# A change to a kernel

A Trainium2 kernel in Tile. Each change is traced through the code before it is run; then its result is given, and at the end why.

## The inputs

The reference program's inputs, by name, type and shape:

~~~text
L0_attn_src: float32 [4, 1024, 128]
L0_attn_ln1_g: float32 [128]
L0_attn_ln1_b: float32 [128]
L0_attn_ln2_g: float32 [128]
L0_attn_ln2_b: float32 [128]
L0_attn_W1: float32 [128, 512]
L0_attn_b1: float32 [512]
L0_attn_W2: float32 [512, 128]
L0_attn_b2: float32 [128]
L0_ffn_gate_w: float32 [8, 128]
L0_ffn_w1: float32 [8, 512, 128]
L0_ffn_b1: float32 [8, 512]
L0_ffn_w2: float32 [8, 128, 512]
L0_ffn_b2: float32 [8, 128]
L0_ffn_sw1: float32 [512, 128]
L0_ffn_sb1: float32 [512]
L0_ffn_sw2: float32 [128, 512]
L0_ffn_sb2: float32 [128]
L0_c: float32 [4, 128]
L0_wmod: float32 [128, 768]
~~~

## The kernel

This version passes the check below. Parts that the changes do not touch are left out, as marked.

~~~python
from contextlib import ExitStack
import concourse.bass as bass
import concourse.tile as tile
from concourse import mybir
from concourse._compat import with_exitstack
# ... lines 6 to 11 stand in the diff
P = 128
D = 128
B, S = 4, 1024
H, DH = 16, 8
W = 32
QT_N = 64
F = 512
# ... lines 19 to 24 stand in the diff
EPS = 1e-5
MASKED = -1e9
@with_exitstack
def adaln_layer(
    ctx: ExitStack,
    tc: tile.TileContext,
    x,
    ln1_g,
    ln1_b,
    ln2_g,
    ln2_b,
    ffw1,
    ffb1,
# ... lines 38 to 46 stand in the diff
    out,
):
    nc = tc.nc
    cp = ctx.enter_context(tc.tile_pool(name="const", bufs=1))
    def const(name, shape, dtype=F32):
        return cp.tile(shape, dtype, tag=name, name=name)
    one = ctx.enter_context(tc.tile_pool(name="one", bufs=1))
    two = ctx.enter_context(tc.tile_pool(name="two", bufs=2))
    small = ctx.enter_context(tc.tile_pool(name="small", bufs=3))
    xr = const("xr", [P, NT, D])
    x_v = x.rearrange("b (t p) d -> b p t d", p=P)
    out_v = out.rearrange("b (t p) d -> b p t d", p=P)
    def load_x(b, half):
        t0 = b * TPB + half * BT
        nc.sync.dma_start(xr[:, t0 : t0 + BT, :], x_v[b][:, half * BT : (half + 1) * BT, :])
    ct = const("ct", [P, B])
    nc.sync.dma_start(ct, c_t)
    load_x(0, 0)
    wm = two.tile([P, 6 * D], F32, tag="ex", name="wm", bufs=3)
    nc.sync.dma_start(wm, wmod)
    load_x(0, 1)
    col = lambda v: v.rearrange("(d one) -> d one", one=1)
    g1t = const("g1t", [P, 1])
    nc.sync.dma_start(g1t, col(ln1_g))
    b1t = const("b1t", [P, 1])
    nc.sync.dma_start(b1t, col(ln1_b))
    gb2 = const("gb2", [B, 2, D])
    nc.sync.dma_start(gb2[:, 0, :], ln2_g.partition_broadcast(B))
    nc.sync.dma_start(gb2[:, 1, :], ln2_b.partition_broadcast(B))
    g1 = const("g1", [P, D])
    nc.sync.dma_start(g1, ln1_g.partition_broadcast(P))
    b1f = const("b1f", [P, D])
    nc.sync.dma_start(b1f, ln1_b.partition_broadcast(P))
    fb2 = const("fb2", [P, D])
    nc.sync.dma_start(fb2, ffb2.partition_broadcast(P))
    f1 = const("f1", [P, F])
    nc.sync.dma_start(f1, ffw1)
    f2 = const("f2", [P, NF, D])
    nc.sync.dma_start(f2, ffw2.rearrange("(c p) d -> p c d", p=P))
    fb1 = const("fb1", [P, NF])
    nc.sync.dma_start(fb1, ffb1)
    gate = const("gate", [P, E])
    nc.sync.dma_start(gate, gate_t)
# ... lines 90 to 104 stand in the diff
        [P, 512], F32, tag="shared", name="shared_bank"
    )
# ... lines 107 to 113 stand in the diff
        return pss.tile(shape or [P, 512], F32, tag="bank", name=name)
    def bcast(v, n=BT):
        return v.unsqueeze(1).to_broadcast([P, n, D])
    sc = const("sc", [P, B])
    nc.scalar.activation(sc, ct, AF.Silu)
    ident = const("ident", [P, P])
    make_identity(nc, ident)
    nhalf = const("nhalf", [P, BT])
    nc.gpsimd.memset(nhalf, -0.5)
    identb = const("identb", [P, P], BF16)
    nc.vector.tensor_copy(identb, ident)
    blk = const("blk", [P, 4])
    nc.vector.tensor_reduce(
        blk, ident.rearrange("p (g j d) -> p j g d", j=4, d=DH), AX.XY, ALU.max
    )
    RQ = QT_N + 3 * H
    seed = const("seed", [RQ, 3, P], BF16)
    shifts = [const(f"shift{v}", [RQ, H, P], BF16) for v in range(3)]
    starts_of = (0, -W, -2 * W)
    def make_seed():
        nc.gpsimd.memset(seed, 0.0)
        for part in range(3):
            nc.gpsimd.affine_select(
                out=seed[QT_N:RQ, 0, 0:H], in_=seed[QT_N:RQ, 0, 0:H], pattern=[[-1, H]],
                compare_op=ALU.not_equal, fill=1.0, base=-H * part, channel_multiplier=1,
            )
        for v, d in enumerate(starts_of):
            rows = seed[0:QT_N, v, :]
            for sign in (1, -1):
                nc.gpsimd.affine_select(
                    out=rows, in_=rows, pattern=[[sign, P]], compare_op=ALU.is_ge,
                    fill=MASKED, base=W + sign * d, channel_multiplier=-sign,
                )
    def spread_seed(v, copy):
        rows = seed[0:QT_N, v, :].unsqueeze(1).to_broadcast([QT_N, H, P])
        heads_rows = seed[QT_N:RQ, 0, 0:H].unsqueeze(2).to_broadcast([3 * H, H, P])
        copy(shifts[v][0:QT_N, :, :], rows)
        copy(shifts[v][QT_N:RQ, :, :], heads_rows)
    masks = [const(f"maskl{v}", [P, 2, QT_N], BF16) for v in range(3)]
    def make_mask(v):
        ml = masks[v]
        nc.gpsimd.memset(ml, 0.0)
        for qi, d in enumerate(((0, -W), (-W, -W), (-W, -2 * W))[v]):
            for sign in (1, -1):
                nc.gpsimd.affine_select(
                    out=ml[:, qi, :], in_=ml[:, qi, :], pattern=[[-sign, QT_N]],
                    compare_op=ALU.is_ge, fill=MASKED, base=W + sign * d, channel_multiplier=sign,
                )
    v9s = [const(f"v9{i}", [P, TPB, H, DH + 1]) for i in range(2)]
    we = const("we", [P, NT, E + 1])
# ... lines 164 to 169 stand in the diff
    spread_seed(0, nc.scalar.copy)
    stats = {}
    def measure(src, tag):
        st = small.tile([P, BT, 6], F32, tag="st", name=f"st_{tag}")
        mv = small.tile([P, BT, 2], F32, tag="mv", name=f"mv_{tag}")
        rs = small.tile([P, BT], F32, tag="rs", name=f"rs_{tag}")
        for t in range(BT):
            nc.vector.bn_stats(st[:, t, :], src[:, t, :])
        for t in range(BT):
            nc.vector.bn_aggr(mv[:, t, :], st[:, t, :])
        nc.gpsimd.tensor_scalar(rs, mv[:, :, 1], EPS, None, ALU.add)
        nc.gpsimd.tensor_tensor(rs, rs, nhalf, ALU.pow)
        stats[tag] = mv, rs
    def apply(dst, src, tag):
        mv, rs = stats.pop(tag)
        for t in range(BT):
# ... lines 186 to 193 stand in the diff
    modt = const("modt", [P, 4, B])
    mod = const("mod", [P, B, 5, D])
    early = one.tile([P, NF * BT * P], F32, tag="hf", name="early")[0:B, :]
    raw = early[:, 0 : 6 * D].rearrange("b (a d) -> b a d", d=D)
    rows = early[:, 6 * D : 11 * D].rearrange("b (a d) -> b a d", d=D)
    pick = early[:, 11 * D : 15 * D].rearrange("b (a d) -> b a d", d=D)
    signs = one.tile([P, BT * P], F32, tag="x1t", name="signs")[0:B, :]
    signs = signs.rearrange("b (s a d) -> b s a d", s=2, d=D)
    def modulation_columns():
        pm = bank("pmt")
        for k, a in enumerate((0, 1, 3, 4)):
            nc.tensor.matmul(
                pm[:, k * B : (k + 1) * B], lhsT=wm[:, a * D : (a + 1) * D], rhs=sc,
                start=True, stop=True,
            )
        pm = pm[:, 0 : 4 * B].rearrange("p (k b) -> p k b", b=B)
        nc.vector.tensor_copy(modt, pm)
        for k in (1, 3):
            nc.vector.tensor_scalar(modt[:, k, :], modt[:, k, :], 1.0, None, ALU.add)
    def modulation_rows():
        for half in range(2):
            pm = bank(f"pmr{half}")[0:B, 0 : 3 * D]
            nc.tensor.matmul(
                pm, lhsT=sc, rhs=wm[:, half * 3 * D : (half + 1) * 3 * D], start=True, stop=True
            )
            nc.scalar.copy(raw[:, 3 * half : 3 * half + 3, :].rearrange("b a d -> b (a d)"), pm)
# ... lines 220 to 222 left out
        nc.vector.tensor_scalar(neg, g, 0.0, None, ALU.is_lt)
        nc.vector.scalar_tensor_tensor(pos, g, 0.25, pos, ALU.max, ALU.mult)
        nc.vector.scalar_tensor_tensor(neg, g, -0.25, neg, ALU.min, ALU.mult)
        nc.vector.tensor_tensor(pos, pos, neg, ALU.add)
        nc.vector.tensor_scalar(rows[:, 0, :], raw[:, 1, :], 1.0, None, ALU.add)
        nc.vector.tensor_copy(rows[:, 1, :], raw[:, 0, :])
        for k in range(2):
            nc.vector.tensor_tensor(rows[:, 2 + k, :], pos[:, 0, :], gb2[:, k, :], ALU.mult)
        nc.vector.tensor_copy(rows[:, 4, :], pos[:, 1, :])
        nc.vector.tensor_copy(pick, ident[0:B, 0:B].unsqueeze(2).to_broadcast([B, B, P]))
    def modulation_spread(b):
        for k0, n in ((0, 3), (3, 2)):
            pm = bank(f"pms{b}_{k0}")[:, 0 : n * D]
            nc.tensor.matmul(
                pm, lhsT=pick[:, b, :], rhs=rows[:, k0 : k0 + n, :].rearrange("b a d -> b (a d)"),
                start=True, stop=True,
            )
            nc.scalar.copy(mod[:, b, k0 : k0 + n, :].rearrange("p a d -> p (a d)"), pm)
    heads = {}
    normed = {}
    def half_of(b, half):
        t0 = b * TPB + half * BT
        return xr[:, t0 : t0 + BT, :]
    def measure_x(b, half):
        measure(half_of(b, half), f"a{b}_{half}")
    def apply_x(b, half):
        if (b, half) == (0, 1):
            n4 = two.tile([P, BT, D], F32, tag="y", name="n4_0_1")
        else:
            n4 = one.tile([P, BT, D], F32, tag="n4", name=f"n4_{b}_{half}")
        apply(n4, half_of(b, half), f"a{b}_{half}")
        normed[b, half] = n4
    def keys(b, half):
        if half == 0:
            heads[b] = (
                two.tile([P, S], F32, tag="kt", name=f"kt{b}"),
                two.tile([P, 4, S], F32, tag="ks", name=f"ks{b}"),
                two.tile([P, 2 * TPB - 2, H, DH + 1], F32, tag="win", name=f"win{b}"),
            )
        kt, ks, _ = heads[b]
        cols = slice(half * BT * P, (half + 1) * BT * P)
        turned(
            kt[:, cols], normed[b, half], modt[:, 1, b : b + 1], modt[:, 0, b : b + 1],
            f"pk{b}_{half}",
        )
    def spread_keys(b, half, j):
        kt, ks, _ = heads[b]
        cols = slice(half * BT * P, (half + 1) * BT * P)
        if j < 2:
            nc.vector.tensor_scalar(ks[:, j, cols], kt[:, cols], blk[:, j : j + 1], None, ALU.mult)
        else:
            nc.scalar.activation(ks[:, j, cols], kt[:, cols], AF.Copy, scale=blk[:, j : j + 1])
    def make_v(b, half):
        n4 = normed.pop((b, half))
        v9 = v9s[b % 2]
        split = lambda v: v.rearrange("p t (h d) -> p t h d", d=DH)
        nc.gpsimd.tensor_tensor(n4, n4, bcast(mod[:, b, 0, :]), ALU.mult)
        nc.gpsimd.tensor_tensor(
            v9[:, half * BT : (half + 1) * BT, :, 0:DH], split(n4), split(bcast(mod[:, b, 1, :])),
            ALU.add,
        )
        if half:
            wins = heads[b][2].rearrange("p (t i) h d -> p i t (h d)", i=2)
            vf = v9.rearrange("p t h d -> p t (h d)")
            n = TPB - 1
            nc.sync.dma_start(wins[0 : P - W, 0, :, :], vf[W:P, 0:n, :])
            nc.sync.dma_start(wins[P - W : P, 0, :, :], vf[0:W, 1:TPB, :])
            nc.sync.dma_start(wins[0:W, 1, :, :], vf[P - W : P, 0:n, :])
            nc.sync.dma_start(wins[W:P, 1, :, :], vf[0 : P - W, 1:TPB, :])
    def window(t, qi):
        return min(max(t * P + qi * QT_N - W, 0), S - P)
    def variant(t):
        return 0 if t == 0 else 2 if t == TPB - 1 else 1
    nms, nqs, exps, pos = {}, {}, {}, {}
    def scores(i):
        b, t = divmod(i, TPB)
        kt, ks, _ = heads[b]
        nm = small.tile([P, H], F32, tag="nm", name=f"nm{i}")
        ps = [psb.tile([P, 2, 4, P], F32, tag="big", name=f"s_{i}_{gp}") for gp in range(2)]
        for g in range(4):
            nc.tensor.matmul(
                ps[g // 2][:, g % 2, :, :],
                lhsT=masks[variant(t)].rearrange("p a q -> p (a q)"),
                rhs=identb.unsqueeze(1).to_broadcast([P, 4, P]),
                start=True, stop=False, skip_group_check=True,
            )
        for qi in range(2):
            q0, k0 = t * P + qi * QT_N, window(t, qi)
            for g in range(4):
                rows = slice(32 * g, 32 * (g + 1))
                nc.tensor.matmul(
                    ps[g // 2][qi * QT_N : (qi + 1) * QT_N, g % 2, :, :],
                    lhsT=kt[rows, q0 : q0 + QT_N], rhs=ks[rows, :, k0 : k0 + P],
                    start=False, stop=True, skip_group_check=True,
                )
        for gp in range(2):
            nc.vector.tensor_reduce(
                nm[:, 8 * gp : 8 * gp + 8].rearrange("p (g j) -> p g j", g=2),
                ps[gp], AX.X, ALU.max, negate=True,
            )
        parts = npads[i % 2][:, QT_N:RQ].rearrange("p (s h) -> p s h", s=3)
        rest = small.tile([P, H], F32, tag="rest", name=f"rest{i}")
# ... lines 325 to 328 left out
    def maxima(i):
        pq = shared_bank[0:RQ, 320 + 64 * (i % 2) : 384 + 64 * (i % 2)].bitcast(BF16)
        nc.tensor.transpose(pq, npads[i % 2], identb)
        nqs[i] = two.tile([RQ, P], BF16, tag="nq", name=f"nq{i}")
        nc.scalar.copy(nqs[i], pq)
    def exponentials(i):
        b, t = divmod(i, TPB)
        kt, ks, _ = heads[b]
        nq = nqs.pop(i)
        ps = [psb.tile([P, 2, 4, 2, QT_N], F32, tag="big", name=f"st_{i}_{gp}") for gp in range(2)]
        for h in range(H):
            g, j = divmod(h, 4)
# ... lines 341 to 354 left out
        for qi in range(2):
            q0, k0 = t * P + qi * QT_N, window(t, qi)
            for g in range(4):
                rows = slice(32 * g, 32 * (g + 1))
                nc.tensor.matmul(
                    ps[g // 2][:, g % 2, :, qi, :],
                    lhsT=kt[rows, k0 : k0 + P], rhs=ks[rows, :, q0 : q0 + QT_N],
# ... lines 362 to 364 left out
    def evaluate(i, gp):
        ex = two.tile([P, 2, 4, 2, QT_N], F32, tag="ex", name=f"ex_{i}_{gp}", bufs=3)
        nc.scalar.activation(ex, exps[i][gp], AF.Exp)
        exps[i, gp] = ex
    blocks = {}
    def values(i, quarter):
        b, t = divmod(i, TPB)
        _, _, win = heads[b]
        v9 = v9s[b % 2]
        if quarter == 0:
            pos[i] = shared_bank[:, 160 * (i % 2) : 160 * (i % 2) + H * (DH + 1)].rearrange(
# ... lines 376 to 378 left out
        gp, g2 = divmod(quarter, 2)
        for j in range(4):
            h = 4 * quarter + j
            for qi in range(2):
                w = 2 * t + qi
                edge = w == 0 or w == 2 * TPB - 1
                v = v9[:, t, h, :] if edge else win[:, w - 1, h, :]
# ... lines 386 to 388 left out
                    start=True, stop=True, skip_group_check=True,
                )
        if quarter < 3:
            return
        if i % BT == 0:
            blocks[i // BT] = two.tile([P, BT, D], F32, tag="y", name=f"y{i // BT}")
        y = blocks[i // BT][:, i % BT, :].rearrange("p (h d) -> p h d", d=DH)
        rd = small.tile([P, H], F32, tag="rd", name=f"rd{i}")
        nc.vector.reciprocal(rd, o[:, :, DH])
        nc.vector.tensor_tensor(y, o[:, :, 0:DH], rd.unsqueeze(2).to_broadcast([P, H, DH]), ALU.mult)
        nc.gpsimd.tensor_tensor(y, y, v9[:, t, :, 0:DH], ALU.add)
    kept = {}
    def x_of(m):
        return xr[:, m * BT : (m + 1) * BT, :]
    def mod_of(m, k):
        return mod[:, m * BT // TPB, k, :]
    def measure_y(m):
        measure(blocks[m], f"b{m}")
    def apply_y(m):
# ... lines 408 to 417 stand in the diff
        hf = one.tile([P, NF, BT * P], F32, tag="hf", name=f"hf_{m}")
        kept[m] = x1, x1t, hf
    def widen(m, c):
        x1, x1t, hf = kept[m]
# ... lines 422 to 427 stand in the diff
        for t in range(BT):
            for c in range(NF):
                nc.tensor.matmul(
                    pg[:, t, :], lhsT=hf[:, c, t * P : (t + 1) * P], rhs=f2[:, c, :],
                    start=c == 0, stop=c == NF - 1,
                )
        kept[m] = x1, pg
    def add_ff(m):
        x1, pg = kept[m]
        nc.vector.tensor_tensor(x1, x1, pg, ALU.add)
    def measure_ff(m):
        measure(kept[m][0], f"c{m}")
    def apply_ff(m):
        x1, _ = kept[m]
        apply(x1, x1, f"c{m}")
        nc.gpsimd.tensor_tensor(x1, x1, bcast(mod_of(m, 2)), ALU.mult)
    def add_x(m):
        nc.vector.tensor_tensor(x_of(m), x_of(m), kept[m][0], ALU.add)
# ... lines 446 to 461 stand in the diff
        routing[m] = lg
    def start_route(m):
        lg = routing[m]
        mx = small.tile([P, BT], F32, tag="mx", name=f"mx{m}")
        nc.vector.tensor_reduce(mx, lg, AX.X, ALU.max, negate=True)
        pr = small.tile([P, BT, E], F32, tag="pr", name=f"pr{m}")
        nc.vector.tensor_tensor(pr, lg, mx.unsqueeze(2).to_broadcast([P, BT, E]), ALU.add)
        routing[m] = pr
# ... lines 470 to 476 stand in the diff
        nc.vector.tensor_tensor(pr, pr, sm.unsqueeze(2).to_broadcast([P, BT, E]), ALU.mult)
        four = [P, BT, E, E]
        other, own = pr.unsqueeze(2).to_broadcast(four), pr.unsqueeze(3).to_broadcast(four)
        gt = small.tile(four, BF16, tag="gt", name=f"gt{m}", bufs=1)
        eq = small.tile(four, BF16, tag="eq", name=f"eq{m}", bufs=1)
        nc.vector.tensor_tensor(gt, other, own, ALU.is_gt)
        nc.vector.tensor_tensor(eq, other, own, ALU.is_equal)
        nc.vector.tensor_tensor(eq, eq, tri.unsqueeze(1).to_broadcast(four), ALU.mult)
        nc.vector.tensor_tensor(gt, gt, eq, ALU.add)
        rk = small.tile([P, BT, E], F32, tag="rk", name=f"rk{m}")
        nc.vector.tensor_reduce(rk, gt, AX.X, ALU.add)
# ... lines 488 to 558 stand in the diff
    at(0, "b", modulation_rows)
    at(0, "A", apply_x, 0, 1)
    at(0, "d", modulation_spread, 0)
    at(0, "B", make_v, 0, 0)
    at(1, "b", keys, 0, 1)
    for j in range(4):
        at(1, "B", spread_keys, 0, 1, j)
    at(1, "B", make_v, 0, 1)
    for b in range(1, B):
        at(b + 1, "a", modulation_spread, b)
    for b in range(1, B):
        i = (b - 1) * TPB
        for half in range(2):
            at(i + 1 + 4 * half, "A", measure_x, b, half)
            at(i + 1 + 4 * half, "B", apply_x, b, half)
            at(i + 2 + 4 * half, "a", keys, b, half)
            for j in range(4):
                at(i + 2 + 4 * half, "B", spread_keys, b, half, j)
            at(i + 3 + 4 * half, "B", make_v, b, half)
    for m in range(NBLK):
        q = m * BT
        at(q + 7, "B", measure_y, m)
        at(q + 8, "A", apply_y, m)
        at(q + 8, "b", turn, m)
        at(q + 8, "d", widen, m, 0)
        at(q + 9, "b", widen, m, 1)
# ... lines 585 to 603 stand in the diff
    measure_x(0, 1)
    for i in range(2):
        for q in range(2):
            own = slice(q * QT_N, (q + 1) * QT_N)
            nc.vector.tensor_copy(npads[i][own, 0:QT_N], identb[own, own])
    make_mask(1)
    for v9 in v9s:
        nc.gpsimd.memset(v9[:, :, :, DH : DH + 1], 1.0)
    nc.gpsimd.memset(we[:, :, E : E + 1], 1.0)
    make_mask(2)
    nc.gpsimd.tensor_tensor(b1f, b1f, fb2, ALU.add)
    nc.gpsimd.memset(tri, 1.0)
    nc.gpsimd.affine_select(
        out=tri, in_=tri, pattern=[[1, E], [-1, E]], compare_op=ALU.is_gt,
# ... lines 618 to 631 stand in the diff
            scores(i)
        if 0 <= i - 1 < NT:
            maxima(i - 1)
        go("b")
        if now:
            values(i - 3, 0)
        go("a")
        if now:
            values(i - 3, 1)
        if before:
            exponentials(i - 2)
            evaluate(i - 2, 0)
        go("d")
        if before:
            evaluate(i - 2, 1)
        go("B")
        if now:
            values(i - 3, 2)
# ... lines 650 to 657 stand in the diff
    from concourse.bass_utils import run_bass_kernel_spmd
# ... lines 659 to 665 stand in the diff
        "ln1_b": attn("ln1_b"),
        "ln2_g": attn("ln2_g"),
        "ln2_b": attn("ln2_b"),
        "ffw1": attn("W1"),
        "ffb1": attn("b1").reshape(NF, P).T,
# ... lines 671 to 679 stand in the diff
    }
    nc = bacc.Bacc("TRN2", target_bir_lowering=False, num_devices=1)
    arrays, args = {}, []
    for name, v in given.items():
        v = np.ascontiguousarray(v)
        arrays[f"in_{name}"] = v
        args.append(
            nc.dram_tensor(f"in_{name}", v.shape, mybir.dt.from_np(v.dtype), kind="ExternalInput").ap()
        )
    args.append(nc.dram_tensor("out_0", (B, S, D), F32, kind="ExternalOutput").ap())
    with tile.TileContext(nc) as tc:
        adaln_layer(tc, *args)
    r = run_bass_kernel_spmd(nc, [arrays], core_ids=[0])
    return r.results[0]["out_0"]
~~~

## The check

Each version is built for the chip and then run in the instruction-level simulator with its race detector on. The run must end, and the outputs must be finite and agree with the reference within bounds. A version can fail by a data race, a semaphore race, a deadlock, NaN or inf, wrong values, a read of memory that it has not written, or a refusal by the build. The simulator fills memory that was never written with NaN and refuses most reads of bytes that still belong to an earlier tile. Tile gives a tile its slot at its first write; tiles of one tag take their slots in the order in which the code first writes them, while other ready work may be reordered; a deadlock over slots is found when the kernel is built. The race detector takes semaphore waits and drains, with what follows from them, as order. Queue order serves between TensorE's matmuls and transposes, except in the row-tile case below; on another engine it does not order a compute instruction's write after an earlier compute instruction's read, whatever the distance. It also counts as data races, when nothing orders them, two engines on one PSUM bank and 32-partition quadrant, reads included; two matmuls from different row tiles of one tiling mode into one bank and quadrant; and two Pool instructions in which different Q7 cores both read or both write the same 16 partitions, the cores being counted from each operand's start partition. A wait on an engine's compute instruction covers its earlier compute instructions. Most reads of SBUF or PSUM bytes last written under another tensor's name are refused, padding included.

## Change 1, to the kernel above

~~~diff
--- before.py
+++ after.py
@@ -6,6 +6,7 @@
 from concourse.masks import make_identity
 F32 = mybir.dt.float32
 BF16 = mybir.dt.bfloat16
+I32 = mybir.dt.int32
 AF = mybir.ActivationFunctionType
 ALU = mybir.AluOpType
 AX = mybir.AxisListType
@@ -19,6 +20,11 @@
 NF = F // P
 E = 8
 BT = 4
+GR = 256
+NG = 2 * 4096 // GR + E
+LIST = 4096 + GR
+ROWS = E * LIST + E * GR
+WROW = F + NF * D + NF
 TPB = S // P
 NT = B * TPB
 NBLK = NT // BT
@@ -38,9 +44,7 @@
     ffw2,
     ffb2,
     gate_t,
-    w1_t,
-    b1_t,
-    w2_t,
+    wcat,
     b2,
     c_t,
     wmod,
@@ -90,15 +94,10 @@
     for b in range(1, B):
         load_x(b, 0)
         load_x(b, 1)
-    b1e = const("b1e", [P, E + 1, NF])
-    nc.sync.dma_start(b1e, b1_t)
     b2e = const("b2e", [E + 1, D])
     nc.sync.dma_start(b2e, b2)
-    w1e = const("w1e", [P, E + 1, F])
-    w2e = const("w2e", [P, E + 1, NF, D])
-    for e in (E, *range(E)):
-        nc.sync.dma_start(w1e[:, e, :], w1_t[e])
-        nc.sync.dma_start(w2e[:, e, :, :], w2_t[e].rearrange("(c p) d -> p c d", p=P))
+    ws = const("ws", [P, WROW])
+    nc.sync.dma_start(ws, wcat[E * P : (E + 1) * P, :])
     psb = ctx.enter_context(tc.tile_pool(name="psb", bufs=3, space=bass.MemoryType.PSUM))
     pss = ctx.enter_context(tc.tile_pool(name="pss", bufs=1, space=bass.MemoryType.PSUM))
     shared_bank = ctx.enter_context(tc.tile_pool(name="psq", bufs=1, space=bass.MemoryType.PSUM)).tile(
@@ -107,7 +106,7 @@
     engines = mybir.EngineType
     ctx.enter_context(
         tc.manual_schedule(
-            engines={engines.PE, engines.DVE, engines.Activation, engines.Pool}
+            engines={engines.PE, engines.DVE, engines.Activation, engines.Pool, engines.SP}
         )
     )
     def bank(name, shape=None):
@@ -164,6 +163,39 @@
     tri = const("tri", [P, E, E])
     npads = [const(f"npad{i}", [P, RQ], BF16) for i in range(2)]
     h2t = const("h2t", [P, NT * P])
+    lists = tc.dram_tile([ROWS, D + 2], F32, name="lists")
+    results = tc.dram_tile([2 * NT * P + 8 * P, D], F32, name="results")
+    tri_p = const("tri_p", [P, P], BF16)
+    ones_p = const("ones_p", [P, P], BF16)
+    list_of = const("list_of", [P, E])
+    place_of = const("place_of", [P, NT])
+    SETS = 8
+    blank = two.tile([P, SETS, D + 2], F32, tag="wg", name="blank", bufs=3)
+    def make_lists():
+        nc.gpsimd.memset(blank, 0.0)
+        nc.gpsimd.iota(
+            blank[:, :, D + 1], pattern=[[1, SETS]], base=2 * NT * P, channel_multiplier=SETS,
+            allow_small_or_imprecise_dtypes=True,
+        )
+        nc.gpsimd.memset(ones_p, 1.0)
+        nc.gpsimd.affine_select(
+            out=tri_p, in_=ones_p, pattern=[[1, P]], compare_op=ALU.is_gt,
+            fill=0.0, base=0, channel_multiplier=-1,
+        )
+        nc.gpsimd.iota(
+            list_of, pattern=[[LIST, E]], base=0, channel_multiplier=0,
+            allow_small_or_imprecise_dtypes=True,
+        )
+        nc.gpsimd.iota(
+            place_of, pattern=[[P, NT]], base=0, channel_multiplier=1,
+            allow_small_or_imprecise_dtypes=True,
+        )
+    def clear_lists(k):
+        n = P * SETS
+        nc.sync.dma_start(
+            lists[k * n : (k + 1) * n, :].rearrange("(p n) c -> p (n c)", n=SETS),
+            blank.rearrange("p n c -> p (n c)"),
+        )
     make_seed()
     make_mask(0)
     spread_seed(1, nc.vector.tensor_copy)
@@ -186,8 +218,10 @@
             nc.vector.tensor_scalar(
                 dst[:, t, :], src[:, t, :], mv[:, t, 0:1], rs[:, t : t + 1], ALU.subtract, ALU.mult
             )
-    def turned(dst, src, scale, shift, name):
-        pt = bank(name)
+    def wide_bank(name):
+        return psb.tile([P, 2, 512], F32, tag="big", name=name)[:, 0, :]
+    def turned(dst, src, scale, shift, name, space=bank):
+        pt = space(name)
         for t in range(BT):
             nc.tensor.transpose(pt[:, t * P : (t + 1) * P], src[:, t, :], ident)
         nc.scalar.activation(dst, pt, AF.Identity, bias=shift, scale=scale)
@@ -408,10 +442,10 @@
         x1 = two.tile([P, BT, D], F32, tag="x1", name=f"x1_{m}")
         apply(x1, blocks.pop(m), f"b{m}")
         kept[m] = (x1,)
-    def turn(m):
+    def turn(m, space=bank):
         (x1,) = kept[m]
         x1t = one.tile([P, BT * P], F32, tag="x1t", name=f"x1t_{m}")
-        turned(x1t, x1, g1t, b1t, f"px1_{m}")
+        turned(x1t, x1, g1t, b1t, f"px1_{m}", space)
         nc.gpsimd.tensor_tensor(x1, x1, bcast(g1), ALU.mult)
         nc.gpsimd.tensor_tensor(x1, x1, bcast(b1f), ALU.add)
         nc.gpsimd.tensor_tensor(x_of(m), x_of(m), bcast(mod_of(m, 3)), ALU.add)
@@ -422,6 +456,15 @@
         pf = bank(f"pf{m}_{c}")
         nc.tensor.matmul(pf, lhsT=f1[:, c * P : (c + 1) * P], rhs=x1t, start=True, stop=True)
         nc.scalar.activation(hf[:, c, :], pf, AF.Relu, bias=fb1[:, c : c + 1])
+    def widen_pair(m, c0):
+        _, x1t, hf = kept[m]
+        pf = psb.tile([P, 2, BT * P], F32, tag="big", name=f"pf{m}_{c0}")
+        for c in range(2):
+            w = f1[:, (c0 + c) * P : (c0 + c + 1) * P]
+            nc.tensor.matmul(pf[:, c, :], lhsT=w, rhs=x1t, start=True, stop=True)
+        for c in range(2):
+            bias = fb1[:, c0 + c : c0 + c + 1]
+            nc.scalar.activation(hf[:, c0 + c, :], pf[:, c, :], AF.Relu, bias=bias)
     def narrow(m):
         x1, _, hf = kept[m]
         pg = bank(f"pg{m}", [P, BT, D])
@@ -446,16 +489,18 @@
         measure(x_of(m), f"d{m}")
     def apply_x2(m):
         apply(kept[m][0], x_of(m), f"d{m}")
-    def turn_again(m):
+    def turn_again(m, space=bank):
         x1, _ = kept.pop(m)
         b = m * BT // TPB
         turned(
             h2t[:, m * BT * P : (m + 1) * BT * P], x1, modt[:, 3, b : b + 1], modt[:, 2, b : b + 1],
-            f"ph{m}",
+            f"ph{m}", space,
         )
     routing = {}
-    def score_experts(m):
-        lg = bank(f"pl{m}")[:, 0 : BT * E].rearrange("p (t e) -> p t e", e=E)
+    def corner(name):
+        return shared_bank
+    def score_experts(m, space=bank):
+        lg = space(f"pl{m}")[:, 0 : BT * E].rearrange("p (t e) -> p t e", e=E)
         for t in range(BT):
             cols = slice((m * BT + t) * P, (m * BT + t + 1) * P)
             nc.tensor.matmul(lg[:, t, :], lhsT=h2t[:, cols], rhs=gate, start=True, stop=True)
@@ -470,7 +515,7 @@
     def route_exp(m):
         nc.scalar.activation(routing[m], routing[m], AF.Exp)
     def route(m):
-        pr = routing.pop(m)
+        pr = routing[m]
         sm = small.tile([P, BT], F32, tag="sm", name=f"sm{m}")
         nc.vector.tensor_reduce(sm, pr, AX.X, ALU.add)
         nc.vector.reciprocal(sm, sm)
@@ -488,71 +533,257 @@
         nc.vector.scalar_tensor_tensor(
             we[:, m * BT : (m + 1) * BT, 0:E], rk, 2.0, pr, ALU.is_lt, ALU.mult
         )
-    accs = {}
-    pair = []
-    def up(m, e):
-        if len(pair) % 2 == 0:
-            pair.append(two.tile([P, 2, NF, BT * P], F32, tag="ks", name=f"hg{m}_{e}"))
-            hg = pair[-1][:, 0, :, :]
+        mine = small.tile([P, BT, E], BF16, tag="mine", name=f"mine{m}", bufs=2)
+        nc.vector.tensor_scalar(mine, rk, 2.0, None, ALU.is_lt)
+        upto = small.tile([P, BT + 1, E], BF16, tag="upto", name=f"upto{m}", bufs=2)
+        if m == 0:
+            nc.vector.memset(upto[:, 0, :], 0.0)
         else:
-            hg = pair.pop()[:, 1, :, :]
+            nc.vector.tensor_copy(upto[:, 0, :], counted[m - 1][:, BT, :])
+        for t in range(BT):
+            nc.vector.tensor_tensor(upto[:, t + 1, :], upto[:, t, :], mine[:, t, :], ALU.add)
+        counted[m] = upto
+        routing[m] = rk, pr, mine
+    counted, listed = {}, {}
+    def turn_back(m, space=bank):
+        pt = space(f"pb{m}")
+        for t in range(BT):
+            cols = slice((m * BT + t) * P, (m * BT + t + 1) * P)
+            nc.tensor.transpose(pt[:, t * P : (t + 1) * P], h2t[:, cols], ident)
+        pt = pt.rearrange("p (t d) -> p t d", d=D)
+        rows2 = [
+            two.tile([P, BT, D + 2], F32, tag=f"row{k}", name=f"row{m}_{k}") for k in range(2)
+        ]
+        for k in range(2):
+            nc.scalar.copy(rows2[k][:, :, 0:D], pt)
+        listed[m] = rows2
+    def count(m, space=bank):
+        _, _, mine = routing[m]
+        pc = space(f"pc{m}")[:, 0 : BT * E]
+        flat = lambda v: v.rearrange("p t e -> p (t e)")
+        nc.tensor.matmul(pc, lhsT=tri_p, rhs=flat(mine), start=True, stop=False)
+        nc.tensor.matmul(pc, lhsT=ones_p, rhs=flat(counted[m][:, 0:BT, :]), start=False, stop=True)
+        routing[m] = (*routing[m], pc.rearrange("p (t e) -> p t e", e=E))
+    def locate(m):
+        rk, pr, _, pc = routing[m]
+        at_row = small.tile([P, BT, E], F32, tag="at_row", name=f"at_row{m}")
+        nc.vector.tensor_tensor(
+            at_row, pc, list_of.unsqueeze(1).to_broadcast([P, BT, E]), ALU.add
+        )
+        routing[m] = rk, pr, at_row
+    def address(m):
+        rk, pr, at_row = routing.pop(m)
+        rowf = small.tile([P, 2, BT], F32, tag="rowf", name=f"rowf{m}")
+        for k in range(2):
+            row = listed[m][k]
+            for v, dst in ((at_row, rowf[:, k, :]), (pr, row[:, :, D])):
+                own = small.tile([P, BT, E], F32, tag="own", name=f"own{m}_{k}")
+                nc.vector.scalar_tensor_tensor(own, rk, float(k), v, ALU.is_equal, ALU.mult)
+                nc.vector.tensor_reduce(dst, own, AX.X, ALU.add)
+            nc.vector.tensor_scalar(
+                row[:, :, D + 1], place_of[:, m * BT : (m + 1) * BT], float(k * NT * P), None,
+                ALU.add,
+            )
+        listed[m] = listed[m], rowf
+    sent = []
+    def alone(inst, group, why):
+        tc.declare_no_dep(inst, group=group, reason=why)
+        tc.add_to_no_dep_group(group, inst)
+    def send(m, t):
+        rows2, rowf = listed[m]
+        for k in range(2):
+            rowi = small.tile([P, 1], I32, tag="rowi", name=f"rowi{m}_{t}_{k}")
+            nc.gpsimd.tensor_copy(rowi, rowf[:, k, t : t + 1])
+            go_out = nc.gpsimd.indirect_dma_start(
+                out=lists, out_offset=bass.IndirectOffsetOnAxis(ap=rowi, axis=0),
+                in_=rows2[k][:, t, :], in_offset=None,
+            )
+            alone(go_out.ins, "lists", "every row of the lists is written by one token")
+            sent.append(go_out.ins)
+    def make_map():
+        pn = bank("pn")[:, 0:E]
+        nc.tensor.matmul(pn, lhsT=ones_p, rhs=counted[NBLK - 1][:, BT, :], start=True, stop=True)
+        big = two.tile([P, 2016], F32, tag="win", name="map")
+        step = big[:, 0:16]
+        nc.gpsimd.iota(
+            step, pattern=[[GR, 16]], base=0, channel_multiplier=0,
+            allow_small_or_imprecise_dtypes=True,
+        )
+        number = big[:, 16 : 16 + NG]
+        nc.gpsimd.iota(
+            number, pattern=[[1, NG]], base=0, channel_multiplier=0,
+            allow_small_or_imprecise_dtypes=True,
+        )
+        more = big[:, 64 : 64 + 16 * E].rearrange("p (e i) -> p e i", i=16)
+        n = big[:, 192 : 192 + E]
+        nc.vector.tensor_copy(n, pn)
+        nc.vector.tensor_tensor(
+            more, n.unsqueeze(2).to_broadcast([P, E, 16]),
+            step.unsqueeze(1).to_broadcast([P, E, 16]), ALU.is_gt,
+        )
+        groups = big[:, 200 : 200 + E]
+        nc.vector.tensor_reduce(groups, more, AX.X, ALU.add)
+        first = big[:, 208 : 208 + E + 1]
+        nc.vector.memset(first[:, 0:1], 0.0)
+        for e in range(E):
+            nc.vector.tensor_tensor(
+                first[:, e + 1 : e + 2], first[:, e : e + 1], groups[:, e : e + 1], ALU.add
+            )
+        done = big[:, 224 : 224 + NG * E].rearrange("p (g e) -> p g e", e=E)
+        nc.vector.tensor_tensor(
+            done, first[:, 1 : E + 1].unsqueeze(1).to_broadcast([P, NG, E]),
+            number.unsqueeze(2).to_broadcast([P, NG, E]), ALU.is_le,
+        )
+        whose = big[:, 544 : 544 + NG]
+        nc.vector.tensor_reduce(whose, done, AX.X, ALU.add)
+        origin = big[:, 584 : 584 + E + 1]
+        nc.vector.tensor_scalar(origin, first, float(-GR), None, ALU.mult)
+        nc.vector.tensor_tensor(origin[:, 0:E], origin[:, 0:E], list_of, ALU.add)
+        nc.vector.tensor_scalar(
+            origin[:, E : E + 1], origin[:, E : E + 1], float(E * LIST), None, ALU.add
+        )
+        names = big[:, 596 : 596 + E + 1]
+        nc.gpsimd.iota(
+            names, pattern=[[1, E + 1]], base=0, channel_multiplier=0,
+            allow_small_or_imprecise_dtypes=True,
+        )
+        own = big[:, 608 : 608 + NG * (E + 1)].rearrange("p (g e) -> p g e", e=E + 1)
+        nc.vector.tensor_tensor(
+            own, whose.unsqueeze(2).to_broadcast([P, NG, E + 1]),
+            names.unsqueeze(1).to_broadcast([P, NG, E + 1]), ALU.is_equal,
+        )
+        nc.vector.tensor_tensor(
+            own, own, origin.unsqueeze(1).to_broadcast([P, NG, E + 1]), ALU.mult
+        )
+        begin = big[:, 968 : 968 + 2 * NG].rearrange("p (k g) -> p k g", k=2)
+        nc.vector.tensor_reduce(begin[:, 0, :], own, AX.X, ALU.add)
+        nc.vector.scalar_tensor_tensor(
+            begin[:, 0, :], number, float(GR), begin[:, 0, :], ALU.mult, ALU.add
+        )
+        nc.vector.tensor_scalar(
+            begin[:, 1, :], whose, float(E - 1), float(P), ALU.min, ALU.mult
+        )
+        nc.vector.tensor_copy(begins, begin)
+    begins = const("begins", [P, 2, NG], I32)
+    fetched = {}
+    def fetch(g):
+        row = nc.sync.value_load(begins[0:1, 0, g : g + 1], min_val=0, max_val=ROWS - GR)
+        whose = nc.sync.value_load(begins[0:1, 1, g : g + 1], min_val=0, max_val=(E - 1) * P)
+        xg = two.tile([P, GR // P, D + 2], F32, tag="xg", name=f"xg{g}", bufs=3)
+        get = nc.sync.dma_start(
+            xg, lists[bass.ds(row, GR), :].rearrange("(j p) c -> p j c", p=P)
+        )
+        if g == 0:
+            for inst in sent:
+                tc.add_manual_dep(
+                    get.ins, inst.name,
+                    mybir.DependencyInfo(mybir.DependencyClass.Sync, mybir.DependencyReason.DATA),
+                    reason="all rows of the lists are there",
+                )
+        wg = two.tile([P, WROW], F32, tag="wg", name=f"wg{g}", bufs=3)
+        nc.sync.dma_start(wg, wcat[bass.ds(whose, P), :])
+        fetched[g] = xg, wg
+    turned_rows, hidden = {}, {}
+    def turn_rows(g):
+        xg, _ = fetched[g]
+        pt = shared_bank[:, 0:GR]
+        for j in range(GR // P):
+            nc.tensor.transpose(pt[:, j * P : (j + 1) * P], xg[:, j, 0:D], ident)
+        xt = two.tile([P, GR], F32, tag="xt", name=f"xt{g}")
+        nc.scalar.copy(xt, pt)
+        turned_rows[g] = xt
+    def group_up(g):
+        _, wg = fetched[g]
+        xt = turned_rows.pop(g)
+        hg = two.tile([P, NF, GR], F32, tag="ks", name=f"hg{g}")
+        ph = psb.tile([P, NF, GR], F32, tag="big", name=f"ph{g}")
+        for c in range(NF):
+            nc.tensor.matmul(
+                ph[:, c, :], lhsT=wg[:, c * P : (c + 1) * P], rhs=xt, start=True, stop=True
+            )
+        for c in range(NF):
+            b = F + NF * D + c
+            nc.scalar.activation(hg[:, c, :], ph[:, c, :], AF.Gelu, bias=wg[:, b : b + 1])
+        hidden[g] = hg
+    arrived = []
+    def group_down(g):
+        xg, wg = fetched.pop(g)
+        hg = hidden.pop(g)
+        py = bank(f"pyg{g}", [P, GR // P, D])
+        for j in range(GR // P):
+            for c in range(NF):
+                nc.tensor.matmul(
+                    py[:, j, :], lhsT=hg[:, c, j * P : (j + 1) * P],
+                    rhs=wg[:, F + c * D : F + (c + 1) * D], start=c == 0, stop=c == NF - 1,
+                )
+        yg = two.tile([P, GR // P, D], F32, tag="yg", name=f"yg{g}", bufs=3)
+        for j in range(GR // P):
+            nc.vector.tensor_scalar(yg[:, j, :], py[:, j, :], xg[:, j, D : D + 1], None, ALU.mult)
+        for j in range(GR // P):
+            to = small.tile([P, 1], I32, tag="to", name=f"to{g}_{j}")
+            nc.gpsimd.tensor_copy(to, xg[:, j, D + 1 : D + 2])
+            go_out = nc.gpsimd.indirect_dma_start(
+                out=results, out_offset=bass.IndirectOffsetOnAxis(ap=to, axis=0),
+                in_=yg[:, j, :], in_offset=None,
+            )
+            alone(go_out.ins, "results", "a result has a place of its own, or one nobody reads")
+            arrived.append(go_out.ins)
+    def combine(m):
+        b, half = divmod(m, TPB // BT)
+        xs = x_of(m)
+        yk = two.tile([P, 2, BT, D], F32, tag="ex", name=f"yk{m}", bufs=3)
+        get = nc.sync.dma_start(
+            yk.rearrange("p k t d -> p k t d"),
+            results[0 : 2 * NT * P, :].rearrange("(k m t p) d -> m p k t d", k=2, t=BT, p=P)[m],
+        )
+        if m == 0:
+            for inst in arrived:
+                tc.add_manual_dep(
+                    get.ins, inst.name,
+                    mybir.DependencyInfo(mybir.DependencyClass.Sync, mybir.DependencyReason.DATA),
+                    reason="all results are there",
+                )
+        nc.vector.tensor_tensor(yk[:, 0, :, :], yk[:, 0, :, :], yk[:, 1, :, :], ALU.add)
+        nc.gpsimd.tensor_tensor(yk[:, 0, :, :], yk[:, 0, :, :], bcast(mod[:, b, 4, :]), ALU.mult)
+        nc.vector.tensor_tensor(xs, xs, yk[:, 0, :, :], ALU.add)
+        nc.sync.dma_start(out_v[b][:, half * BT : (half + 1) * BT, :], xs)
+    def up(m):
+        hg = two.tile([P, NF, BT * P], F32, tag="ks", name=f"hs{m}")
         for c0 in range(0, NF, 2):
-            ph = psb.tile([P, 2, BT * P], F32, tag="big", name=f"ph{m}_{e}_{c0}")
+            ph = psb.tile([P, 2, BT * P], F32, tag="big", name=f"phs{m}_{c0}")
             for c in range(c0, c0 + 2):
                 nc.tensor.matmul(
-                    ph[:, c - c0, :], lhsT=w1e[:, e, c * P : (c + 1) * P],
+                    ph[:, c - c0, :], lhsT=ws[:, c * P : (c + 1) * P],
                     rhs=h2t[:, m * BT * P : (m + 1) * BT * P], start=True, stop=True,
                 )
             for c in range(c0, c0 + 2):
+                b = F + NF * D + c
                 nc.scalar.activation(
-                    hg[:, c, :], ph[:, c - c0, :], AF.Gelu, bias=b1e[:, e, c : c + 1]
-                )
-        return hg
-    def down(m, e, hg):
-        shared = e == E
-        if shared:
-            pw = bank(f"pw{m}", [E + 1, BT * P])
-            for t in range(BT):
-                nc.tensor.transpose(pw[:, t * P : (t + 1) * P], we[:, m * BT + t, :], ident)
-            wt = two.tile([E + 1, BT * P], F32, tag="kt", name=f"wt{m}")
-            nc.vector.tensor_copy(wt, pw)
-            accs[m] = two.tile([P, BT, D], F32, tag="y", name=f"acc{m}")
-        acc = accs[m]
-        py = bank(f"py{m}_{e}", [P, BT, D])
+                    hg[:, c, :], ph[:, c - c0, :], AF.Gelu, bias=ws[:, b : b + 1]
+                )
+        hidden[m, "shared"] = hg
+    weights = {}
+    def weigh(m):
+        pw = shared_bank[0 : E + 1, :]
+        for t in range(BT):
+            nc.tensor.transpose(pw[:, t * P : (t + 1) * P], we[:, m * BT + t, :], ident)
+        weights[m] = two.tile([E + 1, BT * P], F32, tag="kt", name=f"wt{m}")
+        nc.vector.tensor_copy(weights[m], pw)
+    def down(m):
+        hg = hidden.pop((m, "shared"))
+        wt = weights.pop(m)
+        py = bank(f"py{m}", [P, BT, D])
         for t in range(BT):
             cols = slice(t * P, (t + 1) * P)
             for c in range(NF):
                 nc.tensor.matmul(
-                    py[:, t, :], lhsT=hg[:, c, cols], rhs=w2e[:, e, c, :],
-                    start=c == 0, stop=c == NF - 1 and not shared,
-                )
-            if shared:
-                nc.tensor.matmul(py[:, t, :], lhsT=wt[:, cols], rhs=b2e, start=False, stop=True)
-        if shared:
-            nc.vector.tensor_copy(acc, py)
-            return
-        for t in range(BT):
-            nc.vector.scalar_tensor_tensor(
-                acc[:, t, :], py[:, t, :], we[:, m * BT + t, e : e + 1], acc[:, t, :],
-                ALU.mult, ALU.add,
-            )
-        if e == E - 1:
-            b, half = divmod(m, TPB // BT)
-            xs = xr[:, m * BT : (m + 1) * BT, :]
-            nc.vector.tensor_tensor(acc, acc, bcast(mod[:, b, 4, :]), ALU.mult)
-            nc.gpsimd.tensor_tensor(xs, xs, acc, ALU.add)
-            nc.sync.dma_start(out_v[b][:, half * BT : (half + 1) * BT, :], xs)
-    def experts():
-        before = None
-        for m in range(NBLK):
-            for e in (E, *range(E)):
-                hg = up(m, e)
-                yield
-                if before is not None:
-                    down(*before)
-                    yield
-                before = m, e, hg
-        down(*before)
+                    py[:, t, :], lhsT=hg[:, c, cols], rhs=ws[:, F + c * D : F + (c + 1) * D],
+                    start=c == 0, stop=False,
+                )
+            nc.tensor.matmul(py[:, t, :], lhsT=wt[:, cols], rhs=b2e, start=False, stop=True)
+        acc = two.tile([P, BT, D], F32, tag="y", name=f"acc{m}")
+        nc.vector.tensor_tensor(acc, py, bcast(mod_of(m, 4)), ALU.mult)
+        nc.gpsimd.tensor_tensor(x_of(m), x_of(m), acc, ALU.add)
     places = {}
     def at(i, place, f, *args):
         places.setdefault((i, place), []).append(lambda: f(*args))
@@ -585,19 +816,27 @@
         at(q + 9, "d", widen, m, 2)
         at(q + 10, "b", widen, m, 3)
         at(q + 10, "d", narrow, m)
-        at(*((q + 11, "A") if q + 10 < NT + 3 else (q + 10, "d")), add_ff, m)
+        at(q + 11, "A", add_ff, m)
         at(q + 11, "B", measure_ff, m)
         at(q + 12, "B", apply_ff, m)
         at(q + 13, "B", add_x, m)
         at(q + 14, "A", apply_x2, m)
         at(q + 15, "b", turn_again, m)
         at(q + 15, "d", score_experts, m)
-        at(*((q + 16, "A") if q + 15 < NT + 3 else (q + 15, "d")), start_route, m)
+        at(q + 16, "A", start_route, m)
         at(q + 16, "B", route_exp, m)
+        at(q + 16, "c", turn_back, m)
         at(q + 17, "B", route, m)
+        at(q + 18, "c", count, m)
+        at(q + 19, "A", locate, m)
+        at(q + 19, "B", address, m)
+        for t in range(BT):
+            at(q + 19 + t // 2, "C", send, m, t)
+    for k in range(ROWS // (P * SETS)):
+        at(4 + k // 3, "C", clear_lists, k)
     measure_x(0, 0)
+    apply_x(0, 0)
     modulation_columns()
-    apply_x(0, 0)
     keys(0, 0)
     for j in range(4):
         spread_keys(0, 0, j)
@@ -618,14 +857,11 @@
         fill=0.0, base=0, channel_multiplier=0,
     )
     at(1, "B", spread_seed, 2, nc.scalar.copy)
-    work = experts()
-    last = max(i for i, _ in places)
-    for i in range(last + 1):
+    make_lists()
+    for i in range(NT + 3):
         def go(place):
-            for f in places.get((i, place), ()):
+            for f in places.pop((i, place), ()):
                 f()
-            if i > NT + 2 and place in "abcd":
-                next(work)
         now, before = 0 <= i - 3 < NT, 0 <= i - 2 < NT
         go("A")
         if i < NT:
@@ -650,8 +886,100 @@
         go("c")
         if now:
             values(i - 3, 3)
-    for _ in work:
-        pass
+        go("C")
+    def send_all(m, ts=range(BT)):
+        for t in ts:
+            send(m, t)
+    add_ff(6)
+    measure_ff(6)
+    measure_y(7)
+    turn_again(5, wide_bank)
+    locate(4)
+    address(4)
+    up(0)
+    send_all(4)
+    apply_y(7)
+    score_experts(5, corner)
+    start_route(5)
+    route_exp(5)
+    up(1)
+    apply_ff(6)
+    turn(7, wide_bank)
+    weigh(0)
+    route(5)
+    down(0)
+    add_x(6)
+    widen_pair(7, 0)
+    up(2)
+    turn_back(5, wide_bank)
+    count(5, corner)
+    widen_pair(7, 2)
+    locate(5)
+    address(5)
+    weigh(1)
+    down(1)
+    send_all(5)
+    up(3)
+    apply_x2(6)
+    narrow(7)
+    add_ff(7)
+    measure_ff(7)
+    turn_again(6, wide_bank)
+    weigh(2)
+    down(2)
+    apply_ff(7)
+    score_experts(6, corner)
+    start_route(6)
+    route_exp(6)
+    up(4)
+    add_x(7)
+    route(6)
+    weigh(3)
+    down(3)
+    apply_x2(7)
+    turn_back(6, wide_bank)
+    up(5)
+    turn_again(7, wide_bank)
+    count(6, corner)
+    locate(6)
+    address(6)
+    weigh(4)
+    down(4)
+    send_all(6)
+    score_experts(7, corner)
+    start_route(7)
+    route_exp(7)
+    route(7)
+    up(6)
+    turn_back(7, wide_bank)
+    count(7, corner)
+    locate(7)
+    address(7)
+    send_all(7)
+    weigh(5)
+    make_map()
+    down(5)
+    up(7)
+    fetch(0)
+    fetch(1)
+    weigh(6)
+    down(6)
+    fetch(2)
+    weigh(7)
+    down(7)
+    turn_rows(0)
+    turn_rows(1)
+    group_up(0)
+    for g in range(NG):
+        if g + 2 < NG:
+            turn_rows(g + 2)
+        if g + 1 < NG:
+            group_up(g + 1)
+        group_down(g)
+        if g + 3 < NG:
+            fetch(g + 3)
+    for m in range(NBLK):
+        combine(m)
 def kernel(**inputs):
     import concourse.bacc as bacc
     import numpy as np
@@ -659,7 +987,10 @@
     a = {k: np.asarray(v) for k, v in inputs.items()}
     attn = lambda k: a["L0_attn_" + k]
     ffn = lambda k: a["L0_ffn_" + k]
-    rows = lambda v: v.reshape(-1, NF, P).transpose(2, 0, 1)
+    w1 = np.concatenate([ffn("w1"), ffn("sw1")[None]]).transpose(0, 2, 1)
+    w2 = np.concatenate([ffn("w2"), ffn("sw2")[None]]).transpose(0, 2, 1)
+    b1 = np.concatenate([ffn("b1"), ffn("sb1")[None]])
+    split = lambda v: v.reshape(E + 1, NF, P, -1).transpose(0, 2, 1, 3).reshape((E + 1) * P, -1)
     given = {
         "x": attn("src"),
         "ln1_g": attn("ln1_g"),
@@ -671,9 +1002,7 @@
         "ffw2": attn("W2"),
         "ffb2": attn("b2"),
         "gate_t": ffn("gate_w").T,
-        "w1_t": np.concatenate([ffn("w1"), ffn("sw1")[None]]).transpose(0, 2, 1),
-        "b1_t": rows(np.concatenate([ffn("b1"), ffn("sb1")[None]])),
-        "w2_t": np.concatenate([ffn("w2"), ffn("sw2")[None]]).transpose(0, 2, 1),
+        "wcat": np.concatenate([w1.reshape((E + 1) * P, F), split(w2), split(b1)], axis=1),
         "b2": np.concatenate([ffn("b2"), ffn("sb2")[None]]),
         "c_t": a["L0_c"].T,
         "wmod": a["L0_wmod"],
~~~

### Trace

1. Diff in order.
 - Constants: GR=256, NG=40, LIST=4352, ROWS=36864, WROW=1028. Arguments: `wcat` replaces the three expert tensors.
 - Loads: `w1e`, `w2e`, `b1e` go; `ws` [P,1028] comes. SP joins the manually scheduled engines.
 - Setup: DRAM tiles `lists` and `results`; `tri_p`, `ones_p`, `list_of`, `place_of`; `blank` on tag "wg"; `clear_lists`.
 - `turned`, `turn`, `turn_again`, `score_experts` take a `space`; `widen_pair` uses tag "big".
 - `route` adds `mine` and `upto`; new `turn_back`, `count`, `locate`, `address`, `send`.
 - `make_map` on tag "win", `fetch`, `turn_rows`, `group_up`, `group_down`, `combine`; `up`, `weigh`, `down` for the shared expert only.
 - Places: `turn_back` at (q+16,"c"), `count` at (q+18,"c"), `locate` at (q+19,"A"), `send` in a new place "C". The loop ends at i=34, and the remaining calls are written out.
 - Host: builds `wcat`.

2. Do the clears cover `lists`? P*SETS is 1024, and 36864/1024 is 36 chunks, placed at i=4 to i=15 in "C". The first `send` is at i=19. Column D is 0.0 and column D+1 of row r holds 8192 + r%1024, at most 9215. `results` has 8192+1024 = 9216 rows. Every row is written before it is read, and the indices stay in range.

3. Is the group arithmetic right? `more` counts thresholds below n, which gives ceil(n/256). `first` is its running sum, and the groups number at most 39, under NG=40. A spare group gets `whose`=8 and origin E*LIST − GR*first[8], so its rows start at E*LIST + GR*(g − first[8]), inside the E*GR tail. Map columns: `done` 224–544, `whose` 544–584, `origin` 584–593, `own` 608–968, `begin` 968–1048, within 2016. No overlap.

4. Is a place in a list unique? `tri_p` keeps ones where free index exceeds partition, so its matmul counts earlier partitions. `ones_p` with `upto[:, 0:BT, :]` adds earlier tiles. Each per-partition count is at most 32, exact in BF16, and the sums accumulate in fp32. The two matmuls use `start=True, stop=False` then `start=False, stop=True` over the same columns, one clean group. Values hold.

5. Which PSUM slots do the new calls use? `bank` is `pss.tile(shape or [P, 512], F32, tag="bank", name=name)`, and the pool is `tile_pool(name="pss", bufs=1, ...)`. There is one slot: a second "bank" tile cannot be first written until every accessor of the earlier one is done. Each new default-space call in the loop must therefore fall where no earlier bank tile is still awaiting its reader, or where that read does not wait for anything that stands behind the call.

6. `turn_back(m)` at (q+16,"c"). Who is live there? `score_experts(m)` wrote `lg` at (q+15,"d"), and `start_route(m)` reads it at (q+16,"A"), which precedes "c". `narrow` runs at i≡2 mod 4 and `turn_back` at i≡0. `turn_back` itself is drained by `nc.scalar.copy` in the same call. That placement is sound.

7. `count(m)` at (q+18,"c"), i≡2 mod 4. `narrow` is at (q+10,"d"), also i≡2 mod 4. Setting 4a+18 = 4m+10 gives m = a+2. First meeting: a=0, i=18, so `count(0)` and `narrow(2)` share iteration 18. Loop order there is go("d"), `evaluate`, go("B"), `values(15, 2)`, go("c"), `values(15, 3)`, go("C"), then go("A") of i=19.

8. Is `pg2` still held at go("c") of i=18? `narrow(2)` does `pg = bank(f"pg{m}", [P, BT, D])`, writes it on TensorE and keeps it: `kept[m] = x1, pg`. Its only reader is `add_ff`: `nc.vector.tensor_tensor(x1, x1, pg, ALU.add)`, now at `at(q + 11, "A", add_ff, m)`, which is i=19. So `pc = space(f"pc{m}")` in `count(0)` asks for the one slot while its release depends on a VectorE instruction traced later.

9. Can VectorE reach `add_ff(2)` while TensorE waits at `count(0)`? PE and DVE are both under `tc.manual_schedule`, so each keeps code order. On VectorE, (19,"A") comes after the end of `values(15, 3)`, where `nc.vector.reciprocal(rd, o[:, :, DH])` needs the quarter-3 matmuls. Those matmuls stand behind `count(0)` on TensorE. Cycle: `count(0)` waits for release of `pg2`; the release waits for `add_ff(2)`; that stands behind the reciprocal; the reciprocal waits for matmuls behind `count(0)`.

10. Is there a second closure without the attention work? In (19,"A") the list holds `locate(0)` ahead of `add_ff(2)`, because the loop over m appends m=0's entries first. `locate` reads `pc`: `nc.vector.tensor_tensor(at_row, pc, ...)`. It waits for `count(0)`, which waits for `add_ff(2)`, which stands behind `locate(0)`. This closes the cycle on VectorE alone.

11. Could the slot be taken in another order? Tiles of one tag are first written in code order, and `pg2`'s matmuls precede `pc0`'s on TensorE. `pg2` has been written and its reader remains. The Trainium skill's overview page says that engines run their own streams and meet only through semaphores, so nothing preempts a wait. The deadlock holds for every input.

12. Did the old placement avoid this? Between (q+10,"d") and (q+11,"A") the earlier places printed hold no bank user in "B" or "c" at those iterations, while `keys`, `turn_again` and `widen` sit in "a", "b" and "d". The new `count` is the first to enter the gap. In the written-out tail `count(5, corner)` goes to `shared_bank`, so it avoids the slot, but the loop's `count(0)` comes much sooner.

13. Remaining places, briefly. Padding rows: 10240 − 8192 = 2048 rows go to 1024 spare `results` rows from scatters that `alone` declares independent. The `to` slots (three) order scatter n after n−3, since the index copy into a reused slot waits for the earlier scatter. Scatters at distance 1 or 2 could meet on a row only for particular expert loads, such as expert 7 ending on residue 0 before the first spare group. That is possible, not certain.

14. Space: `w1e` and `w2e` free 36,864 bytes per partition. `ws` adds 4112, "wg" 12,480, the rows 8320, "xg" 3120, "yg" 3072, "xt" 2048, with small tiles on top. Growth is near zero or negative, so no refusal for space is suggested. `wg`, `xg` and `yg` have three slots, and `fetch(g + 3)` follows `group_down(g)`, so those turn over.

15. Weighing. The cycle at i=18 between `count(0)`, the single "bank" slot and `add_ff(2)` is certain on every schedule and is met at build, before any run. The possible DRAM collision of padding scatters would need a run. The forecast is a deadlock over the PSUM slot.

Verdict before the run: it deadlocks (chance of passing: 4 in 100).

### Result

The version deadlocked.

~~~text
DeadlockException: Deadlock detected!
Tile pc0_2488 (needed by I-2489, InstMatmult from kernel.py::564) is waiting for a slot of tag 'bank' of pool 'pss' (bufs=1); all of that tag's slots are held by pg2_2457.
If the tiles on a line above must be live at the same time, raise bufs= for their tag or give some of them another tag.
  line 1019, in kernel: with tile.TileContext(nc) as tc:
~~~

## Trying a fix

Steps 7 to 10 found it: `pc0_2488` is `count(0)` at (18,"c"), and `pg2_2457` is `narrow(2)`'s tile, kept for `add_ff(2)` at (19,"A"). A repair must let `count` take and release tag 'bank' before `narrow`; (17,"c") directly follows `route(0)`.

~~~diff
--- before.py
+++ after.py
@@ -828,6 +828,6 @@
         at(q + 16, "c", turn_back, m)
         at(q + 17, "B", route, m)
-        at(q + 18, "c", count, m)
-        at(q + 19, "A", locate, m)
+        at(q + 17, "c", count, m)
+        at(q + 18, "A", locate, m)
         at(q + 19, "B", address, m)
         for t in range(BT):
@@ -895,5 +895,4 @@
     measure_y(7)
     turn_again(5, wide_bank)
-    locate(4)
     address(4)
     up(0)
~~~

`locate` at (q+18,"A") drains `pc` before `keys`, `widen` and `narrow` of that iteration. For m=4 both places, 33 and 34, lie inside the loop, so the written-out `locate(4)` must go. No tile or byte is added. The remaining risk is a fault the build stop hid: padding scatters meeting in `results`, or the dynamic fetches. Chance of passing: 66 in 100.

The patched version was refused by the build.

~~~text
ValueError: Unable to balance aps with more than 3 dims for APs yk0_7925 and results_147 with shapes [128, 8, 1, 128] and [128, 2, 4, 128]; aps [[1024, 128], [128, 8], [1, 1], [1, 128]] and [[128, 128], [524288, 2], [16384, 4], [1, 128]]
  Generated at kernel.py:735
  line 1018, in kernel: with tile.TileContext(nc) as tc:
~~~

### A second try, on top of the first

The run no longer reports the deadlock over `pg2`; the message is another fault, raised for a DMA and hidden behind the first. `yk0_7925` is the tile of `combine(0)`, `results_147` its source. One load takes both k: the source is [128, 2, 4, 128] with steps 128, 524288, 16384 and 1. The steps are 32·128·128 for k and 128·128 for t, so k and t cannot merge, while in `yk` they merge into one run of 8. The change's own `get` in `combine` thus needs four dims, and the build balances at most three. One load per k leaves p, t and d on both sides, as `load_x` has. `fetch` has only p, j and c. Both loads of `combine(0)` must keep the dependency on `arrived`.

~~~diff
--- before.py
+++ after.py
@@ -733,15 +733,19 @@
         xs = x_of(m)
         yk = two.tile([P, 2, BT, D], F32, tag="ex", name=f"yk{m}", bufs=3)
-        get = nc.sync.dma_start(
-            yk.rearrange("p k t d -> p k t d"),
-            results[0 : 2 * NT * P, :].rearrange("(k m t p) d -> m p k t d", k=2, t=BT, p=P)[m],
-        )
-        if m == 0:
-            for inst in arrived:
-                tc.add_manual_dep(
-                    get.ins, inst.name,
-                    mybir.DependencyInfo(mybir.DependencyClass.Sync, mybir.DependencyReason.DATA),
-                    reason="all results are there",
-                )
+        for k in range(2):
+            r0 = (k * NT + m * BT) * P
+            get = nc.sync.dma_start(
+                yk[:, k, :, :],
+                results[r0 : r0 + BT * P, :].rearrange("(t p) d -> p t d", p=P),
+            )
+            if m == 0:
+                for inst in arrived:
+                    tc.add_manual_dep(
+                        get.ins, inst.name,
+                        mybir.DependencyInfo(
+                            mybir.DependencyClass.Sync, mybir.DependencyReason.DATA
+                        ),
+                        reason="all results are there",
+                    )
         nc.vector.tensor_tensor(yk[:, 0, :, :], yk[:, 0, :, :], yk[:, 1, :, :], ALU.add)
         nc.gpsimd.tensor_tensor(yk[:, 0, :, :], yk[:, 0, :, :], bcast(mod[:, b, 4, :]), ALU.mult)
~~~

Row r0 + t·128 + p is the row the old pattern named, so the values stay and each side has three dims. The tile and its bytes are unchanged; `combine` issues 16 loads in place of 8. What remains is what only a run shows: scatters of padding rows meeting in `results`, and the order of the dynamic loads after the scatters. That keeps the chance moderate. Chance of passing: 62 in 100.

The patched version passed the check.

The pass confirms both causes; it was not run on a chip. The patch cures both faults and keeps the change, giving up the iteration between `route` and `count`. The first patch alone was refused; the second was not run without the first.

"must let `count` take and release": a place after `add_ff` where no other "bank" tile awaits its reader, or another bank, could serve too. "directly follows": `values(14, 2)` stands between. "must keep the dependency": the first load's wait covers the second on SP, which keeps code order.

## Why change 1 failed

With `bufs=1`, a tile's first write needs the previous tile's last read done, and that read may not stand behind it. The pool's definition gives the count. Before the change nothing printed took a bank between `narrow` and `add_ff`; past the loop's attention work, `add_ff` moved to (q+10,"d") itself.

The second rule: both sides of a DMA must fit three dims after merging. The old `x` and `out` transfers kept to p, t and d.

On a chip. The build stops while the instructions are being ordered, so no program exists and nothing reaches a chip.

The trace in hindsight. Steps 7 to 9 decided the first fault: they found `count(0)` at i=18, between `narrow(2)` and `add_ff(2)`.

No step counted the dims of the load in `combine`, so the second fault went unseen until the first was mended.

Step 10 is false in "closes the cycle on VectorE alone": `count(0)`'s TensorE matmul is part of that cycle.

Step 13 is false in "distance 1 or 2". Neighbouring scatters have opposite `j`, and group starts are multiples of 256, so their padding rows differ modulo 256; of the two, only distance 2 can meet. That possible collision remains in the patched version, which leaves the scatters and spare rows alone.

Step 9's code order under `tc.manual_schedule` rested on unprinted library code; the results agree with it.

To carry over. When a new call takes a tile from a single-slot tag, list every iteration where an earlier tile of that tag is written in one place and read in a later one. Where the new call falls between them, check that the read does not wait, through the order of the engines, for anything that stands behind the new call's first write. For each new DMA, count the dims that are left on both sides after merging.
